# A change to a kernel

A Trainium2 kernel in Tile. Each change is traced through the code before it is run; then its result is given, and at the end why.

## The inputs

The reference program's inputs, by name, type and shape:

~~~text
x: float32 [3125, 256]
src: int32 [103125]
dst: int32 [103125]
edge_type_500: int32 [103125]
L0_gnn_mask_embed: float32 [256]
L0_gnn_Wl: float32 [3, 256, 256]
L0_gnn_Wr: float32 [3, 256, 256]
L0_gnn_b: float32 [3, 256]
L0_gnn_gamma: float32 [3, 256]
L0_gnn_beta: float32 [3, 256]
L0_gnn_rmean: float32 [3, 256]
L0_gnn_rvar: float32 [3, 256]
L0_ffn_gate_w: float32 [256, 16]
L0_ffn_gate_b: float32 [16]
L0_ffn_w1: float32 [16, 256, 512]
L0_ffn_b1: float32 [16, 512]
L0_ffn_w2: float32 [16, 512, 256]
L0_ffn_b2: float32 [16, 256]
L0_ffn_gamma: float32 [256]
L0_ffn_beta: float32 [256]
L1_gnn_relation_emb: float32 [500, 256]
L1_gnn_msg_w: float32 [4, 64, 64]
L1_gnn_msg_b: float32 [4, 64]
L1_gnn_upd_w: float32 [4, 64, 64]
L1_gnn_upd_b: float32 [4, 64]
L1_gnn_gate_w: float32 [1, 256]
L1_gnn_gate_b: float32 [1]
L1_ffn_Wr: float32 [256, 8]
L1_ffn_br: float32 [8]
L1_ffn_ln_g: float32 [8, 256]
L1_ffn_ln_b: float32 [8, 256]
L1_ffn_W1: float32 [8, 256, 1024]
L1_ffn_b1: float32 [8, 1024]
L1_ffn_W2: float32 [8, 1024, 256]
L1_ffn_b2: float32 [8, 256]
~~~

## The kernel

This version passes the check below. Parts that the changes do not touch are left out, as marked.

~~~python
import math
from contextlib import ExitStack
from itertools import islice
import concourse.bass as bass
import concourse.tile as tile
from concourse import mybir
from concourse._compat import with_exitstack
F32 = mybir.dt.float32
BF = mybir.dt.bfloat16
F16 = mybir.dt.float16
I32 = mybir.dt.int32
U32 = mybir.dt.uint32
# ... lines 13 to 16 left out
DRAM = bass.MemoryType.DRAM
P = 128
# ... lines 19 to 22 left out
ET = 806
D = 256
KD = D // P
NREL = 500
EPS = 1e-5
TOP = 2
WH = 20
NS = NB + 1
SP = 9
# ... lines 32 to 36 left out
    return bass.AP(tensor=ap.tensor, offset=ap.offset, ap=[[0, P], [1, n]])
@with_exitstack
def gnn_moe_kernel(
    ctx: ExitStack,
# ... lines 41 to 47 left out
):
    nc = tc.nc
    const = ctx.enter_context(tc.tile_pool(name="const", bufs=1))
    dram = ctx.enter_context(tc.tile_pool(name="dram", bufs=1, space=DRAM))
# ... lines 52 to 54 left out
    iota_p = const.tile([P, 1], F32, name="iota_p")
    nc.gpsimd.iota(iota_p, pattern=[[0, 1]], base=0, channel_multiplier=1,
                   allow_small_or_imprecise_dtypes=True)
    ident = const.tile([P, P], F32, name="ident")
    nc.vector.tensor_scalar(ident, iota_n, iota_p, None, op0=ALU.is_equal)
    before = const.tile([P, P], BF, name="before")
    nc.vector.tensor_scalar(before, iota_n, iota_p, None, op0=ALU.is_gt)
# ... lines 62 to 65 left out
    nc.vector.tensor_scalar(place_1, iota_p, 1.0, None, op0=ALU.add)
# ... lines 67 to 73 left out
    def layernorm(pool, src_of, dst_of, name):
# ... lines 75 to 83 left out
        for b in range(NB):
            nc.vector.tensor_scalar(dst_of(b), src_of(b), mv[:, b, 0:1], rstd[:, b:b + 1],
                                    op0=ALU.subtract, op1=ALU.mult)
    def transpose(dst, rows, psum, name, step=1):
        pt = psum.tile([P, KD, P], F32, name=name)
        for k in range(KD):
            cols = rows[:, k * P:(k + 1) * P] if step == 1 else rows[:, k:D:KD]
# ... lines 91 to 109 left out
    def normalize(pool, src, name):
# ... lines 111 to 117 left out
        rows = pool.tile([P, D], F32, name=name)
        nc.vector.tensor_scalar(rows, src, mv[:, 0:1], sd, op0=ALU.subtract, op1=ALU.mult)
        return rows
    graph = ctx.enter_context(ExitStack())
    edges = graph.enter_context(tc.tile_pool(name="edges", bufs=1))
    inv_dst = edges.tile([P, NB], F32, name="inv_dst")
    rs_dst = edges.tile([P, NB], F32, name="rs_dst")
    rs_src = edges.tile([P, NB], F32, name="rs_src")
    loops = edges.tile([1, 1], I32, name="loops")
    sound = edges.tile([P, 2], F32, name="sound")
    main_t = edges.tile([P, NB * NS], I32, name="main_t")
    main_d = edges.tile([P, NB, NS], F16, name="main_d")
    excess = edges.tile([P, NB, 3, NS], F16, name="excess")
    n_excess = edges.tile([P, NB], F32, name="n_excess")
    spill_s = edges.tile([P, NB, SP], I32, name="spill_s")
    spill_d = edges.tile([P, NB, SP], F16, name="spill_d")
    spill_t = edges.tile([P, NB, SP], I32, name="spill_t")
    def edge_ends(pool, *which):
        out = []
        for name, ap in which:
            out.append(pool.tile([P, ET], I32, name=f"{name}_i"))
            nc.sync.dma_start(out[-1], ap)
        return out
    def split(pool, ids, parts):
        for of, op, by, more in parts:
            part = pool.tile([P, ET], I32, name="part", bufs=1)
# ... lines 144 to 147 left out
        nc.scalar.activation(root, deg, AF.Sqrt)
        nc.vector.reciprocal(rs, root)
    def one_hot(pool, column, b, name="oh", bufs=8):
        oh = pool.tile([P, P], F32, name=name, bufs=bufs)
        nc.vector.tensor_scalar(oh, iota_n, column, float(-b * P), op0=ALU.subtract,
                                op1=ALU.is_equal)
        return oh
    def sum_all(width, fetch, column_of, scale, acc, work, psum, count):
        with tc.For_i(0, count, 1) as i:
            def column(a, dtype):
                c = work.tile([P, 1], dtype, name=f"far_column{dtype}", bufs=4)
                nc.vector.tensor_copy(c, a[:, bass.ds(i, 1)])
                return c
            rows = fetch(column)
            d = column(column_of, F32)
            for b in range(NB):
                oh = one_hot(work, d, b)
                ps = psum.tile([P, width], F32, name="ps", bufs=3)
                nc.tensor.matmul(ps, oh, rows, start=True, stop=True)
                if scale is None:
                    nc.vector.tensor_add(acc[:, b, :], ps, acc[:, b, :])
                else:
                    nc.vector.scalar_tensor_tensor(acc[:, b, :], ps, scale[:, b:b + 1],
                                                   acc[:, b, :], op0=ALU.mult, op1=ALU.add)
    def gather(pool, table, width, ids, name, bufs):
        rows = pool.tile([P, width], F32, name=name, bufs=bufs)
        nc.gpsimd.indirect_dma_start(out=rows, out_offset=None, in_=table,
                                     in_offset=bass.IndirectOffsetOnAxis(ap=ids, axis=0))
        return rows
    W = D + 1
# ... lines 178 to 184 stand in the diff
        nc.sync.dma_start(gw_sb, bcast(g1_gw, D))
# ... lines 186 to 192 stand in the diff
            dot = pre.tile([NR, 1], F32, name="dot", bufs=2)
            nc.vector.tensor_mul(prod, rel[:, g, :D].rearrange("p (k c) -> p k c", k=4),
                                 gw_sb[:NR, :].rearrange("p (c k) -> p k c", k=4))
            nc.vector.tensor_reduce(dot, prod, AX.XY, ALU.add)
# ... lines 197 to 203 stand in the diff
    stage = rel_ctx.enter_context(tc.tile_pool(name="rel_stage", bufs=4))
    landing = []
    def fetch_relations(n, after):
        for i in islice(next_r, n):
            g = of_group[i]
            rows = stage.tile([P, RG, W], F32, name="rel_rows")
            types = paced[:, g[0]:g[-1] + 1]
            nc.vector.scalar_tensor_tensor(
                types, after[:, :len(g)], 0, main_t[:, g[0]:g[-1] + 1],
# ... lines 213 to 219 stand in the diff
    def store_relations():
        if not landing:
            return
        i, rows = landing.pop()
        n = len(of_group[i])
        nc.sync.dma_start(r_seq[i], rows[:, :n, :].rearrange("p r w -> p (r w)"))
    cells = dram.tile([NB, P, NB * P], BF, name="cells")
    words = dram.tile([P, 6, ET], F16, name="edge_words")
    main_s = dram.tile([NB, NS, P], F16, name="main_s")
    f0_x = dram.tile([NP, D], F32, name="f0_x")
    f0_total = dram.tile([NP + TS, D], F32, name="f0_total")
    base = dram.tile([NP, D], F32, name="base")
    acc_d = dram.tile([NB, P, W], F32, name="acc_d")
    h = xs
    with ExitStack() as block:
        keep = block.enter_context(tc.tile_pool(name="g0_keep", bufs=1))
        ww = keep.tile([P, 3, KD, 2 * D], F32, name="ww")
        shift = keep.tile([P, 3 * D], F32, name="shift")
        raw_dst = keep.tile([P, NB], F32, name="raw_dst")
        rs_slow = keep.tile([P, NB], F32, name="rs_slow")
        fast = block.enter_context(ExitStack())
        rows_p = fast.enter_context(tc.tile_pool(name="g0_rows", bufs=1))
        part_hi = rows_p.tile([P, NB, 2, D], BF, name="part_hi")
        part_lo = rows_p.tile([P, NB, D + 2], BF, name="part_lo")
        own = rows_p.tile([P, NB, D], F32, name="own")
        work = fast.enter_context(tc.tile_pool(name="g0_work", bufs=2))
        def spread(b, layer, pt, g):
            hT = work.tile([P, KD, P], F32, name="hT")
            for k in range(KD):
                nc.tensor.transpose(pt[:, k * P:(k + 1) * P], h[:, b, k * P:(k + 1) * P], ident)
# ... lines 250 to 271 left out
        def finish(b, z, layer):
# ... lines 273 to 278 left out
            nc.vector.scalar_tensor_tensor(zt, z[:, :D], inv_dst[:, b:b + 1], own[:, b, :],
                                           op0=ALU.mult, op1=ALU.add)
# ... lines 281 to 283 left out
            else:
# ... lines 285 to 287 left out
                nc.vector.scalar_tensor_tensor(xs[:, b, :], zt, sound[:, 0:1], xt, op0=ALU.mult,
                                               op1=ALU.add)
            return zt
        with ExitStack() as first:
            one = first.enter_context(tc.tile_pool(name="g0_one", bufs=1))
            begin = one.tile([1, 2 * NB], I32, name="begin")
            with ExitStack() as prep:
                pre = prep.enter_context(tc.tile_pool(name="g0_pre", bufs=1))
                psum = prep.enter_context(tc.tile_pool(name="g0_preps", bufs=2, space=PSUM))
                ids = []
                for ap in (src, dst, etype):
                    ids.append(pre.tile([P, ET], I32, name="ids", bufs=2))
# ... lines 300 to 307 left out
                for name, ap in (("b", g0_b), ("gamma", g0_gamma), ("beta", g0_beta),
                                 ("rmean", g0_rmean), ("rvar", g0_rvar)):
                    bn[name] = pre.tile([P, 3 * D], F32, name=f"bn_{name}")
                    nc.scalar.dma_start(bn[name], bcast(ap, 3 * D))
                TF = 13
                first_i = pre.tile([ET // TF, TF], I32, name="first_i")
                nc.sync.dma_start(first_i, dst[0:1, :].rearrange("o (p k) -> (o p) k", k=TF))
                first_f = pre.tile([ET // TF, TF], F32, name="first_f")
                nc.vector.tensor_copy(first_f, first_i)
                nodes = pre.tile([ET // TF, 2 * NB, TF], F32, name="nodes")
                nc.gpsimd.iota(nodes, pattern=[[P // 2, 2 * NB], [0, TF]], base=0,
                               channel_multiplier=0, allow_small_or_imprecise_dtypes=True)
                nc.vector.tensor_tensor(
                    nodes, first_f[:, None, :].to_broadcast([ET // TF, 2 * NB, TF]), nodes,
                    op=ALU.is_lt)
                tiles_f = pre.tile([ET // TF, 2 * NB], F32, name="tiles_f")
                nc.vector.tensor_reduce(tiles_f, nodes, AX.X, ALU.add)
                ones_f = pre.tile([ET // TF, 1], F32, name="ones_f")
# ... lines 326 to 328 left out
                begin_f = pre.tile([1, 2 * NB], F32, name="begin_f")
                nc.vector.tensor_scalar(begin_f, n_before, -1.0, 0.0, op0=ALU.add, op1=ALU.max)
                nc.vector.tensor_scalar(begin, begin_f, float(ET - WH), None, op0=ALU.min)
                word = pre.tile([P, 6, ET], F16, name="word")
                key, s1, d1, et, at, cap = (word[:, i, :] for i in range(6))
                hi_s, hi_d = cap, et
                split(pre, ids[0], ((hi_s, ALU.logical_shift_right, 7, 0.0),
                                    (s1, ALU.bitwise_and, 127, 1.0)))
                split(pre, ids[1], ((hi_d, ALU.logical_shift_right, 7, 0.0),
                                    (key, ALU.logical_shift_right, 6, 0.0),
                                    (d1, ALU.bitwise_and, 63, 1.0)))
                nc.vector.scalar_tensor_tensor(key, key, 32.0, hi_s, op0=ALU.mult, op1=ALU.add)
# ... lines 341 to 357 left out
                layernorm(pre, lambda b: h[:, b, :], lambda b: h[:, b, :], "ln1")
# ... lines 359 to 375 left out
            NC = 2 * NB
            go_on = one.tile([P, NC, WS], F16, name="go_on")
            nc.gpsimd.memset(go_on, 1.0)
            nc.gpsimd.memset(go_on[:, :, :2], 0.0)
            member = [one.tile([P, NC, WS], F16, name=f"member{i}") for i in range(2)]
            for m in member:
                nc.gpsimd.memset(m[:, :, :2], 0.0)
            steps = first.enter_context(tc.tile_pool(name="g0_steps", bufs=2))
            psum = first.enter_context(tc.tile_pool(name="g0_ps1", bufs=1, space=PSUM))
# ... lines 385 to 390 left out
            def load(b):
                win = steps.tile([P, 6, 2, WH], F16, name="win", bufs=2)
                for half in range(2):
                    c = 2 * b + half
                    at_tile = nc.sync.value_load(begin[0:1, c:c + 1], min_val=0, max_val=ET - WH)
                    nc.sync.dma_start(win[:, :, half, :], words[:, :, bass.ds(at_tile, WH)])
                return win
            def rank(b, win):
# ... lines 399 to 402 left out
                nc.vector.tensor_scalar(kb, key, float(-64 * b), None, op0=ALU.add)
# ... lines 404 to 406 left out
                prior = psum.tile([P, NC, 4], F32, name="prior")
# ... lines 408 to 412 left out
                upto = steps.tile([P, NC, WS], F16, name="upto", bufs=1)
                nc.vector.tensor_tensor_scan(
                    upto.rearrange("p a t -> p (a t)"), go_on.rearrange("p a t -> p (a t)"),
                    m.rearrange("p a t -> p (a t)"), 0.0, op0=ALU.mult, op1=ALU.add)
                nc.vector.tensor_mul(upto[:, :, 2:], upto[:, :, 2:], m[:, :, 2:])
                upto_v = upto.rearrange("p (h c) t -> p h c t", h=2)
                place = psum.tile([P, 2, WH], F32, name="place")
                for sh in range(NB):
                    nc.tensor.matmul(place, ident_bf, upto_v[:, :, sh, 2:], start=sh == 0,
                                     stop=sh == NB - 1)
                ri = steps.tile([P, 2, WH], I32, name="ri")
                nc.vector.tensor_scalar(ri, place, -1.0, None, op0=ALU.add)
                qi = steps.tile([P, 2, WH], I32, name="qi")
                nc.vector.tensor_scalar(qi, ri, 7, 63, op0=ALU.logical_shift_right,
                                        op1=ALU.bitwise_and)
                slot = steps.tile([P, 2, WH], F16, name="slot")
                nc.vector.scalar_tensor_tensor(slot, qi, -128.0, ri, op0=ALU.mult, op1=ALU.add)
                nc.vector.tensor_scalar(slot[:, 1, :], slot[:, 1, :], -1.0, float(P - 1),
                                        op0=ALU.mult, op1=ALU.add)
# ... lines 432 to 434 left out
                nc.vector.scalar_tensor_tensor(to, over, 64.0, at, op0=ALU.mult, op1=ALU.add)
# ... lines 436 to 439 left out
            def permute(b, win, slot, to):
# ... lines 441 to 444 left out
                hit = steps.tile(all_of, F16, name="hit", bufs=1)
                nc.vector.tensor_tensor(
                    hit, two(to)[:, :, None, :].to_broadcast(all_of),
                    iota_tile[:, None, :, :].to_broadcast(all_of), op=ALU.is_equal)
                put = steps.tile([P, 2 * n, 3, NS, 2], F16, name="put")
                for i in range(3):
                    nc.vector.tensor_tensor(
                        put[:, :, i, :, :], hit,
                        two(win[:, 1 + i, :, :])[:, :, None, :].to_broadcast(all_of), op=ALU.mult)
                ends = psum.tile([P, 2, 3, NS], F32, name="ends")
                for half in range(2):
                    oh = one_hots(two(slot)[:, half * n:(half + 1) * n, :], n, iota_0, P,
                                  "oh_slot", n)
                    for t in range(WH):
                        nc.tensor.matmul(ends[:, half, :, :], oh[:, t // 2, :, t % 2],
                                         put[:, half * n + t // 2, :, :, t % 2],
                                         start=t == 0, stop=t == WH - 1)
                held = steps.tile([P, 3, NS, 2], F16, name="held")
                nc.scalar.activation(held, ends.rearrange("p h i t -> p i t h"), AF.Copy)
                for t in range(2):
                    nc.scalar.activation(held[:, :, b + t, 1], ends[:, 1, :, b + 1 - t], AF.Copy)
                return held
            def lay(b, held):
                free = steps.tile([P, NS], F16, name="free")
                nc.vector.tensor_scalar(free, held[:, 0, :, 0], 0.0, None, op0=ALU.is_equal)
                main = steps.tile([P, 3, NS], F16, name="main")
                nc.vector.tensor_tensor(main, held[:, :, :, 1],
                                        free[:, None, :].to_broadcast([P, 3, NS]), op=ALU.mult)
                nc.vector.tensor_sub(excess[:, b, :, :], held[:, :, :, 1], main)
# ... lines 474 to 480 stand in the diff
                nc.scalar.activation(rows_sb, rows, AF.Copy)
                nc.sync.dma_start(main_s[b], rows_sb)
            def build(b, held):
                cell = steps.tile([P, NB, P], BF, name="cell", bufs=2)
                for group in (range(0, 8), range(8, 16), range(16, NB)):
                    tiles = [t for sh in group for t in slot_tiles(b, sh)]
                    oh = [one_hots(held[:, i, tiles[0]:tiles[-1] + 1, :], len(tiles), iota_1p,
                                   width, f"oh_end{i}", 10) for i, width in enumerate((P, P // 2))]
                    for sh0 in range(group[0], group[-1] + 1, 4):
                        n = min(4, NB - sh0)
                        ps = psum.tile([P, 4, P], F32, name="block", bufs=2)
                        for sh in range(sh0, sh0 + n):
                            at_sh = slot_tiles(b, sh)
                            for half in range(2):
                                for t in at_sh:
                                    s_oh, d_oh = (o[:, t - tiles[0], :, half] for o in oh)
                                    nc.tensor.matmul(
                                        ps[:, sh - sh0, half * 64:(half + 1) * 64], s_oh, d_oh,
                                        start=t == at_sh[0], stop=t == at_sh[-1])
                        nc.scalar.activation(cell[:, sh0:sh0 + n, :], ps[:, :n, :], AF.Copy)
                nc.sync.dma_start(cells[b], cell.rearrange("p a q -> p (a q)"))
                return cell
            SB = -(-NB // 3)
            def words_of(held):
                return held.rearrange("p i t h -> p (i t h)").bitcast(I32)
            loaded, ranked, moved, built = {}, {}, {}, {}
            for i in range(NB + 3):
                if i < NB:
                    loaded[i] = load(i)
# ... lines 510 to 525 left out
                if 0 <= i - 3 < NB:
                    z = sums_of(i - 3, built.pop(i - 3), 0, psum)
                    done = finish(i - 3, z, 0)
                    if i > 3:
                        fetch_relations(1, done.bitcast(I32))
        with ExitStack() as flags:
            one = flags.enter_context(tc.tile_pool(name="g0_deg0", bufs=1))
            psum = flags.enter_context(tc.tile_pool(name="g0_ps0", bufs=1, space=PSUM))
# ... lines 534 to 537 left out
            row = one.tile([P, 1], F32, name="row")
# ... lines 539 to 543 left out
            nc.vector.tensor_scalar(sound[:, 0:1], some, float(ET * P), None, op0=ALU.is_equal)
            nc.vector.tensor_scalar(loops, sound[0:1, 0:1], 0.0, None, op0=ALU.is_equal)
        n_slow = nc.values_load(loops[0:1, 0:1], min_val=0, max_val=1)
        with ExitStack() as slow:
            one = slow.enter_context(tc.tile_pool(name="g0_slow", bufs=1))
            slow_work = slow.enter_context(tc.tile_pool(name="g0_slow_work", bufs=2))
            psum = slow.enter_context(tc.tile_pool(name="g0_slow_ps", bufs=2, space=PSUM))
            dst_f = one.tile([P, ET], F32, name="dst_f0")
            table = dram.tile([NP, D], F32, name="h_rows")
# ... lines 553 to 555 left out
            with tc.For_i(0, n_slow, 1):
# ... lines 557 to 563 left out
                ends = []
                for name, ids in (("d", dst_i), ("s", src_i)):
                    ends.append([one.tile([P, ET], F32, name=f"{part}_{name}")
                                 for part in ("hi", "lo")])
                    split(one, ids, ((ends[-1][0], ALU.logical_shift_right, 7, 0.0),
                                     (ends[-1][1], ALU.bitwise_and, 127, 0.0)))
                nc.vector.memset(deg, 0.0)
                with tc.For_i(0, ET, 1) as i:
                    for e in range(2):
                        oh = []
                        for part, n in zip(ends[e], (NB, P)):
# ... lines 575 to 586 left out
                for layer in range(3):
                    nc.sync.dma_start(table_v, h)
                    nc.vector.memset(acc, 0.0)
                    sum_all(D, lambda column: gather(slow_work, table, D, column(src_i, I32), "rows", 3),
                            dst_f, None, acc, slow_work, psum, ET)
                    for b in range(NB):
                        mean = slow_work.tile([P, D], F32, name="mean")
                        nc.vector.tensor_scalar(mean, acc[:, b, :], inv_dst[:, b:b + 1], None,
                                                op0=ALU.mult)
                        z = psum.tile([P, D], F32, name="ps", bufs=3)
                        for half, rows in enumerate((mean, h[:, b, :])):
                            rT = slow_work.tile([P, KD, P], F32, name="rT")
                            transpose(rT, rows, psum, "pt")
# ... lines 600 to 612 left out
        with ExitStack() as later:
            load = later.enter_context(tc.tile_pool(name="g0_load", bufs=4))
            psum = later.enter_context(tc.tile_pool(name="g0_ps2", bufs=2, space=PSUM))
            one = later.enter_context(tc.tile_pool(name="g0_deg", bufs=1))
# ... lines 617 to 625 left out
            pk = later.enter_context(tc.tile_pool(name="g0_pack", bufs=2))
            spill_tile = one.tile([P, NB, NS], F16, name="spill_tile")
            spill_slot = one.tile([P, NB, NS], F16, name="spill_slot")
            def places(b, psum):
# ... lines 630 to 635 left out
                nc.vector.tensor_tensor_scan(upto, ones[:, :NS], n[:, 1, :], 0.0, op0=ALU.mult,
# ... lines 637 to 639 left out
                ri = pk.tile([P, NS], I32, name="ri")
                nc.vector.tensor_tensor(ri, upto, n[:, 0, :], op=ALU.add)
                qi = pk.tile([P, NS], I32, name="qi")
                nc.vector.tensor_scalar(qi, ri, 7, None, op0=ALU.logical_shift_right)
                nc.vector.scalar_tensor_tensor(spill_slot[:, b, :], qi, -128.0, ri, op0=ALU.mult,
                                               op1=ALU.add)
                nc.vector.scalar_tensor_tensor(spill_tile[:, b, :], valid, -64.0, qi, op0=ALU.mult,
                                               op1=ALU.add)
                return qi
            def pack(b, psum):
                def two(a):
                    return a.rearrange("p (t two) -> p t two", two=2)
                to, slot = spill_tile[:, b, :], spill_slot[:, b, :]
                d1 = pk.tile([P, NS], F16, name="d1")
                nc.vector.tensor_scalar(d1, excess[:, b, 1, :], 64.0, None, op0=ALU.add)
                all_of = [P, NS // 2, SP, 2]
                hit = pk.tile(all_of, F16, name="hit")
                nc.vector.tensor_tensor(hit, two(to)[:, :, None, :].to_broadcast(all_of),
                                        iota_sp[:, None, :, :].to_broadcast(all_of),
                                        op=ALU.is_equal)
                put = pk.tile([P, NS // 2, 4, SP, 2], F16, name="put")
                for i, ids in enumerate((excess[:, b, 0, :], d1, excess[:, b, 2, :], columns)):
                    nc.vector.tensor_tensor(put[:, :, i, :, :], hit,
                                            two(ids)[:, :, None, :].to_broadcast(all_of),
                                            op=ALU.mult)
                oh = pk.tile([P, NS // 2, P, 2], BF, name="oh_spill")
                nc.vector.tensor_tensor(
                    oh, two(slot)[:, :, None, :].to_broadcast([P, NS // 2, P, 2]),
                    iota_0[:, None, :, :].to_broadcast([P, NS // 2, P, 2]), op=ALU.is_equal)
                yield
                ends = psum.tile([P, 4, SP], F32, name="spill_ends", bufs=1)
                for t in range(NS):
                    nc.tensor.matmul(ends, oh[:, t // 2, :, t % 2], put[:, t // 2, :, :, t % 2],
# ... lines 673 to 679 stand in the diff
                nc.vector.scalar_tensor_tensor(past, past, 128.0, ends[:, 0, :], op0=ALU.mult,
                                               op1=ALU.add)
                nc.vector.tensor_scalar(spill_s[:, b, :], past, -1.0, 0.0, op0=ALU.add, op1=ALU.max)
            zeros = one.tile([P, W], F32, name="zeros")
            nc.gpsimd.memset(zeros, 0.0)
            nc.scalar.dma_start(acc_d.rearrange("b p w -> p b w"),
                                zeros[:, None, :].to_broadcast([P, NB, W]))
            deg = one.tile([P, NB], F32, name="deg_src")
            nc.vector.memset(deg, 0.0)
            def load_cell(b):
                cell = load.tile([P, NB, P], BF, name="cell2")
                nc.sync.dma_start(cell.rearrange("p a q -> p (a q)"), cells[b])
                return cell
            def ahead_of(load_of, n):
                loads = {}
                for b in range(NB + n):
                    if b < NB:
                        loads[b] = load_of(b)
                    if b >= n:
                        yield loads.pop(b - n)
            def spread_later(b, layer):
                spread(b, layer, psum.tile([P, D], F32, name="pt"),
                       psum.tile([P, 2 * D], F32, name="g"))
            for b in range(NB):
                spread_later(b, 1)
            for b, cell in enumerate(ahead_of(load_cell, 2)):
                z = sums_of(b, cell, 1, psum,
                            {12: lambda: fetch_relations(1, places(b, psum))})
                d = work.tile([P, NB], F32, name="some_src")
                nc.vector.tensor_reduce(d, cell, AX.X, ALU.add)
                nc.vector.tensor_add(deg, deg, d)
                done = finish(b, z, 1)
                fetch_relations(1, done.bitcast(I32))
            gate = gate_of(one, f0_gw, f0_gb, 16)
            packs = [pack(b, psum) for b in range(NB)]
            rows = {}
            def chosen(b):
                rT = pk.tile([P, KD, P], F32, name="rT")
                pt = psum.tile([P, D], F32, name="pt")
                normed = rows.pop(b)
# ... lines 720 to 725 left out
                fetch_relations(1, top_v[:, b, :].bitcast(I32))
# ... lines 727 to 730 left out
            for b, cell in enumerate(ahead_of(load_cell, 2)):
# ... lines 732 to 736 left out
                fetch_relations(1, done.bitcast(I32))
                rows[b] = normalize(pk, xs[:, b, :], "f0_rows")
                for table in (f0_x, f0_total):
                    nc.sync.dma_start(table[b * P:(b + 1) * P, :], rows[b])
                if b == 0:
                    for i in range(TS // P):
                        nc.sync.dma_start(f0_total[NP + i * P:NP + (i + 1) * P, :], rows[b])
# ... lines 744 to 750 left out
            nc.vector.scalar_tensor_tensor(rs_src, rs_src, sound[:, 0:1], rs_slow, op0=ALU.mult,
# ... lines 752 to 754 left out
            nc.vector.tensor_scalar(full, full, float(SP * P), None, op0=ALU.is_le)
# ... lines 756 to 759 left out
    def moe(tag, n_exp, hidden, b1, w1, w2, b2, act, ln, x_rows, total, usual,
# ... lines 761 to 764 left out
        with ExitStack() as block:
            keep = block.enter_context(tc.tile_pool(name=f"{tag}_keep", bufs=1))
            tok_g = keep.tile([P, nq], I32, name="tok_g")
            tok_s = keep.tile([P, nq], I32, name="tok_s")
            wt_q = keep.tile([P, nq], F32, name="wt_q")
            exp_i = keep.tile([1, nt], I32, name="exp_i")
            more = keep.tile([1, 1], I32, name="more_tiles")
# ... lines 772 to 776 left out
            with ExitStack() as route:
                one = route.enter_context(tc.tile_pool(name=f"{tag}_one", bufs=1))
                work = route.enter_context(tc.tile_pool(name=f"{tag}_rwork", bufs=3))
                psum = route.enter_context(tc.tile_pool(name=f"{tag}_rps", bufs=2, space=PSUM))
# ... lines 781 to 810 left out
                nc.vector.tensor_scalar(token_here, iota_p, float(N - (NB - 1) * P), None,
                                        op0=ALU.is_lt)
                for c in range(TOP):
                    nc.vector.tensor_scalar(chose[c][:, :, NB - 1], chose[c][:, :, NB - 1],
                                            token_here, None, op0=ALU.mult)
# ... lines 816 to 825 left out
                nc.vector.tensor_tensor_scan(
                    upto.rearrange("p e b -> p (e b)"), go_on.rearrange("p e b -> p (e b)"),
                    n_of.rearrange("p e b -> p (e b)"), 0.0, op0=ALU.mult, op1=ALU.add)
                tiles_i = one.tile([P, n_exp], I32, name="tiles_i")
                nc.vector.tensor_scalar(tiles_i, upto[:, :, NB - 1], float(TS - 1), None, op0=ALU.add)
# ... lines 831 to 834 left out
                nc.vector.tensor_tensor_scan(end, ones[:, :n_exp], tiles, 0.0, op0=ALU.mult,
# ... lines 836 to 838 left out
                nc.vector.tensor_scalar(start, start, float(TS), None, op0=ALU.mult)
                at = one.tile([P, n_exp, NB], F32, name="at")
# ... lines 841 to 850 left out
                nc.vector.tensor_scalar(behind, token_here, -float(nq * P), float(nq * P),
                                        op0=ALU.mult, op1=ALU.add)
                nc.vector.tensor_scalar(slot_f[:, :, NB - 1], slot_f[:, :, NB - 1], behind, None,
                                        op0=ALU.add)
                slot_i = one.tile([P, TOP, NB], I32, name="slot_i")
                nc.vector.tensor_copy(slot_i, slot_f)
                part = one.tile([P, TOP, NB], I32, name="part")
                slot_hi = one.tile([P, TOP, NB], F32, name="slot_hi")
                slot_lo = one.tile([P, TOP, NB], F32, name="slot_lo")
                for of, op, by in ((slot_hi, ALU.logical_shift_right, 7),
                                   (slot_lo, ALU.bitwise_and, 127)):
# ... lines 862 to 867 left out
                for c in range(TOP):
# ... lines 869 to 874 left out
                    for i, what in enumerate((token, wt[:, c, :])):
                        nc.vector.tensor_tensor(put[:, :, i, :], hit,
                                                what[:, :, None].to_broadcast(all_of),
                                                op=ALU.mult)
# ... lines 879 to 889 left out
                nc.vector.scalar_tensor_tensor(none, pq[:, 0, :], 0.0,
                                               spare.rearrange("p t h -> p (t h)"),
                                               op0=ALU.is_equal, op1=ALU.mult)
# ... lines 893 to 901 left out
                nc.vector.tensor_scalar(exp_t, exp_t, float(n_exp - 1), None, op0=ALU.min)
                nc.vector.tensor_copy(exp_i, exp_t[0:1, :])
                nc.vector.tensor_scalar(more, end[0:1, n_exp - 1:n_exp], float(usual), None,
                                        op0=ALU.is_gt)
                row_i = one.tile([3 * 32, 1], I32, name="row_i")
                nc.vector.tensor_copy(row_i, iota_p[:3 * 32, :])
                nc.vector.tensor_scalar(row_i, row_i, 31, None, op0=ALU.bitwise_and)
                row = one.tile([3 * 32, 1], F32, name="row")
# ... lines 910 to 923 left out
            with ExitStack() as run:
                wpool = run.enter_context(tc.tile_pool(name=f"{tag}_w", bufs=3))
                work = run.enter_context(tc.tile_pool(name=f"{tag}_work", bufs=3))
                psum = run.enter_context(tc.tile_pool(name=f"{tag}_ps", bufs=2, space=PSUM))
                ahead = {}
                def fetch(t):
                    ahead[t] = [gather(work, x_rows, D, tok_g[:, q:q + 1], "xt", 8)
                                for q in range(t * (TS // P), (t + 1) * (TS // P))]
                def expert_tile(t):
# ... lines 933 to 945 left out
                    for k in range(KD):
                        if ln is None:
                            nc.vector.tensor_copy(xT[:, k, :], pt[:, k, :])
                        else:
                            nc.vector.tensor_scalar(xT[:, k, :], pt[:, k, :],
                                                    ln_t[:, 0, k, t:t + 1], ln_t[:, 1, k, t:t + 1],
                                                    op0=ALU.mult, op1=ALU.add)
# ... lines 953 to 968 left out
                    for half in range(TS // P):
                        q = t * (TS // P) + half
                        of = slice(half * P, (half + 1) * P)
                        py = psum.tile([P, D], F32, name="py")
# ... lines 973 to 978 left out
                        nc.vector.tensor_scalar(y, py, wt_q[:, q:q + 1], None, op0=ALU.mult)
                        st = nc.gpsimd.indirect_dma_start(
                            out=total, in_=y, in_offset=None,
                            out_offset=bass.IndirectOffsetOnAxis(ap=tok_s[:, q:q + 1], axis=0),
                            compute_op=ALU.add)
                        if half:
                            tc.declare_no_dep(st.ins, group=f"{tag}_add{t}", reason="other rows")
# ... lines 986 to 1001 left out
    with ExitStack() as block:
        keep = block.enter_context(tc.tile_pool(name="f0_tokens", bufs=1))
        beta = keep.tile([P, D], F32, name="beta")
        nc.scalar.dma_start(beta, bcast(f0_beta, D))
        fetch_relations(10, top_v[:, NB - 1, :].bitcast(I32))
        moe("f0", 16, 512, f0_b1, f0_w1, f0_w2, f0_b2, AF.Relu, None, f0_x, f0_total, 34,
            lambda t: t < NB and nc.vector.tensor_add(xs[:, t, :], xs[:, t, :], beta))
        fetch_relations(len(of_group), beta.bitcast(I32))
        store_relations()
    rel_ctx.close()
    h_rows = dram.tile([NP, W], F32, name="hc_rows")
    f1_x = dram.tile([NP, D], F32, name="f1_x")
    f1_total = dram.tile([NP + TS, D], F32, name="f1_total")
    with ExitStack() as block:
        keep = block.enter_context(tc.tile_pool(name="g1_keep", bufs=1))
        h = keep.tile([P, NB, D], F32, name="hc")
        part = keep.tile([P, NB, 3, W + 1], BF, name="hc_part")
        rs_main = keep.tile([P, NB], F32, name="rs_main")
        nc.vector.tensor_scalar(rs_main, rs_dst, sound[:, 1:2], None, op0=ALU.mult)
# ... lines 1021 to 1027 left out
        with ExitStack() as prep:
            pre = prep.enter_context(tc.tile_pool(name="g1_pre", bufs=1))
# ... lines 1030 to 1033 left out
            for kern, w, name in ((km, g1_mwt, "mw"), (ku, g1_uwt, "uw")):
                w_sb = pre.tile([P, 4, 64], F32, name=name)
# ... lines 1036 to 1038 left out
                for bo in range(4):
                    for bi in range(4):
                        i, sign = blades[bo][bi]
                        k, half = divmod(bi, 2)
                        rows = slice(half * 64, (half + 1) * 64)
                        nc.vector.tensor_scalar(kern[rows, k, bo * 64:(bo + 1) * 64],
                                                w_sb[rows, i, :], float(sign), None, op0=ALU.mult)
            G = 5
            gamma = pre.tile([P, D], F32, name="gamma")
            nc.scalar.dma_start(gamma, bcast(f0_gamma, D))
            def stats(rows_of, name):
                mv = pre.tile([P, G, 2], F32, name=f"{name}_mv", bufs=2)
                for i in range(G):
                    st = pre.tile([P, 6], F32, name=f"{name}_st", bufs=4)
                    nc.vector.bn_stats(st, rows_of(i))
                    nc.vector.bn_aggr(mv[:, i, :], st)
                rstd = pre.tile([P, G], F32, name=f"{name}_rstd", bufs=2)
# ... lines 1056 to 1058 left out
            def end_ffn(b0, xl):
                mv, rstd = stats(lambda i: xl[:, i, :], "ln3")
                for i in range(G):
                    nc.vector.scalar_tensor_tensor(xl[:, i, :], xl[:, i, :], mv[:, i, 0:1], gamma,
                                                   op0=ALU.subtract, op1=ALU.mult)
                    nc.vector.scalar_tensor_tensor(xs[:, b0 + i, :], xl[:, i, :],
                                                   rstd[:, i:i + 1], xs[:, b0 + i, :],
                                                   op0=ALU.mult, op1=ALU.add)
            def start_clifford(b0):
                mv, rstd = stats(lambda i: xs[:, b0 + i, :], "ln4")
                away = pre.tile([P, G], F32, name="away", bufs=2)
                nc.vector.scalar_tensor_tensor(away, mv[:, :, 0], -1.0, rstd, op0=ALU.mult,
                                               op1=ALU.mult)
                for i in range(G):
                    b = b0 + i
                    nc.scalar.activation(h[:, b, :], xs[:, b, :], AF.Identity,
                                         scale=rstd[:, i:i + 1], bias=away[:, i:i + 1])
                    hs = pre.tile([P, W], F32, name="hs", bufs=4)
                    nc.scalar.activation(hs[:, :D], h[:, b, :], AF.Copy, scale=rs_src[:, b:b + 1])
                    nc.vector.tensor_copy(hs[:, D:W], rs_src[:, b:b + 1])
                    nc.sync.dma_start(h_rows[b * P:(b + 1) * P, :], hs)
                    nc.scalar.activation(part[:, b, 0, :W], hs, AF.Copy)
                    rest = pre.tile([P, W], F32, name="hs_rest", bufs=4)
                    nc.vector.tensor_sub(rest, hs, part[:, b, 0, :W])
                    nc.scalar.activation(part[:, b, 1, :W], rest, AF.Copy)
                    nc.vector.tensor_sub(part[:, b, 2, :W], rest, part[:, b, 1, :W])
            for b0 in range(0, NB + G, G):
                if b0 < NB:
                    xl = pre.tile([P, G, D], F32, name="xl", bufs=3)
                    nc.scalar.dma_start(xl, bucket_rows(f0_total, b0, G))
                    end_ffn(b0, xl)
                if b0 > 0:
                    start_clifford(b0 - G)
        with ExitStack() as slow:
            one = slow.enter_context(tc.tile_pool(name="g1_slow", bufs=1))
            work = slow.enter_context(tc.tile_pool(name="g1_slow_work", bufs=3))
            psum = slow.enter_context(tc.tile_pool(name="g1_slow_ps", bufs=1, space=PSUM))
            with tc.For_i(0, n_slow, 1):
# ... lines 1097 to 1107 stand in the diff
                nc.sync.dma_start(acc_d.rearrange("b p w -> p b w"), acc)
        with ExitStack() as run:
            work = run.enter_context(tc.tile_pool(name="g1_work", bufs=2))
            psum = run.enter_context(tc.tile_pool(name="g1_ps", bufs=1, space=PSUM))
            def end_of(b, ps):
                more = work.tile([P, W], F32, name="more")
                nc.sync.dma_start(more, acc_d[b])
                g = work.tile([P, W], F32, name="g")
                nc.vector.scalar_tensor_tensor(g, ps, rs_main[:, b:b + 1], more,
                                               op0=ALU.mult, op1=ALU.add)
                yield
                gT = work.tile([P, KD, P], F32, name="gT")
                transpose(gT, g, psum, "pt")
                yield
                pa = psum.tile([P, D], F32, name="pa")
                for k in range(KD):
                    nc.tensor.matmul(pa, gT[:, k, :], km[:, k, :], start=k == 0, stop=k == KD - 1)
                u = work.tile([P, D], F32, name="u")
                nc.vector.scalar_tensor_tensor(u, mb, g[:, D:W], h[:, b, :],
                                               op0=ALU.mult, op1=ALU.add)
                nc.vector.tensor_add(u, pa, u)
                yield
                uT = work.tile([P, KD, P], F32, name="uT")
                transpose(uT, u, psum, "pt")
                yield
                po = psum.tile([P, D], F32, name="pa")
                for k in range(KD):
                    nc.tensor.matmul(po, uT[:, k, :], ku[:, k, :], start=k == 0, stop=k == KD - 1)
                o = work.tile([P, D], F32, name="o")
                nc.vector.tensor_add(o, po, ub)
# ... lines 1138 to 1143 left out
                rows = normalize(work, xs[:, b, :], "f1_rows")
                yield
                rT = work.tile([P, KD, P], F32, name="gT")
                transpose(rT, rows, psum, "pt")
                again = normalize(work, rows, "f1_again")
# ... lines 1149 to 1158 left out
                s_oh = work.tile([P, NS, P], BF, name="s_oh")
                nc.vector.tensor_scalar(s_oh.rearrange("p t q -> p (t q)"), s_row, place_1, None,
                                        op0=ALU.is_equal)
                return s_oh
            def drops(ids):
                n = ids.shape[1]
                d_oh = work.tile([P, DG, P], F32, name="d_oh", bufs=4)
                nc.vector.tensor_tensor(d_oh[:, :n, :], ids[:, :, None].to_broadcast([P, n, P]),
                                        iota_1[:, None, :].to_broadcast([P, n, P]),
                                        op=ALU.is_equal)
                return d_oh
            def relation(m):
                if m % (RC * RG) == 0:
                    held[0] = work.tile([P, RC, RG, W], F32, name="rg_seq", bufs=4)
                    first_g = m // RG
                    for i, g in enumerate(of_group[first_g:first_g + RC]):
                        nc.sync.dma_start(
                            held[0][:, i, :len(g), :].rearrange("p r w -> p (r w)"),
                            r_seq[first_g + i])
                return held[0][:, m // RG % RC, m % RG, :]
            def summands():
                for b in range(NB):
                    s_oh = picks(b)
                    order = sorted([((t + 0.5) / NS, 0, t) for t in range(NS)] +
                                   [((t + 0.4) / SP, 1, t) for t in range(SP)])
                    d_oh = {}
                    for n, (_, spilled, t) in enumerate(order):
                        ids = spill_d[:, b, :] if spilled else main_d[:, b, :]
                        if t % DG == 0:
                            d_oh[spilled] = drops(ids[:, t:min(t + DG, ids.shape[1])])
# ... lines 1189 to 1195 stand in the diff
                            for i in (2, 1, 0):
                                nc.tensor.matmul(hg, s_oh[:, t, :], part[:, sh, i, :W],
                                                 start=i == 2, stop=i == 0)
                            rg = relation(b * NS + t)
                        nc.vector.tensor_mul(prod, hg, rg)
                        yield (b, prod, d_oh[spilled][:, t % DG, :], n == 0,
                               n == len(order) - 1)
            ahead, ends, ps = [], None, {}
            def add(b, prod, d_oh, is_first, is_last):
                if is_first:
                    ps[b] = psum.tile([P, W], F32, name="ps", bufs=2)
                nc.tensor.matmul(ps[b], d_oh, prod, start=is_first, stop=is_last)
                return end_of(b, ps.pop(b)) if is_last else None
            n = 0
            for summand in summands():
                ahead.append(summand)
                if len(ahead) > 2:
                    ends = add(*ahead.pop(0)) or ends
                    n += 1
                    if ends is not None and n % 3 == 0:
                        next(ends, None)
            for summand in ahead:
                ends = add(*summand) or ends
            for _ in ends:
                pass
    graph.close()
    moe("f1", 8, 1024, f1_b1, f1_w1, f1_w2, f1_b2, AF.Gelu, (f1_lng, f1_lnb), f1_x, f1_total, 29)
    nc.sync.dma_start(out, f1_total[:N, :])
_INS = [
    "x", "src", "dst", "edge_type_500",
# ... lines 1226 to 1234 left out
def _laid_out(name, a):
# ... lines 1236 to 1239 left out
    elif name in ("src", "dst", "edge_type_500"):
        fill = 0 if name == "edge_type_500" else NP - 1
        a = np.concatenate([a, np.full(ET * P - E, fill, a.dtype)]).reshape(ET, P).T
# ... lines 1243 to 1245 left out
def kernel(**inputs):
# ... lines 1247 to 1250 left out
    for name in _INS:
        a = _laid_out(name, inputs[name])
        arrays[f"in_{name}_dram"] = a
        args.append(nc.dram_tensor(f"in_{name}_dram", a.shape, mybir.dt.from_np(a.dtype),
                                   kind="ExternalInput").ap())
    args.append(nc.dram_tensor("out_0_dram", (N, D), F32, kind="ExternalOutput").ap())
# ... lines 1257 to 1260 left out
~~~

## The check

Each version is built for the chip and then run in the instruction-level simulator with its race detector on. The run must end, and the outputs must be finite and agree with the reference within bounds. A version can fail by a data race, a semaphore race, a deadlock, NaN or inf, wrong values, a read of memory that it has not written, or a refusal by the build. The simulator fills memory that was never written with NaN and refuses most reads of bytes that still belong to an earlier tile. Tile gives a tile its slot at its first write; tiles of one tag take their slots in the order in which the code first writes them, while other ready work may be reordered; a deadlock over slots is found when the kernel is built. The race detector takes semaphore waits and drains, with what follows from them, as order. Queue order serves between TensorE's matmuls and transposes, except in the row-tile case below; on another engine it does not order a compute instruction's write after an earlier compute instruction's read, whatever the distance. It also counts as data races, when nothing orders them, two engines on one PSUM bank and 32-partition quadrant, reads included; two matmuls from different row tiles of one tiling mode into one bank and quadrant; and two Pool instructions in which different Q7 cores both read or both write the same 16 partitions, the cores being counted from each operand's start partition. A wait on an engine's compute instruction covers its earlier compute instructions. Most reads of SBUF or PSUM bytes last written under another tensor's name are refused, padding included.

## Change 1, to the kernel above

~~~diff
--- before.py
+++ after.py
@@ -178,7 +178,10 @@
     RG = 3
     NM = NB * NS
     of_group = [range(t, min(t + RG, NM)) for t in range(0, NM, RG)]
-    r_rows = dram.tile([NREL, W], F32, name="r_rows")
+    NC, WIDE = 4, 384
+    r_rows = dram.tile([NC * NREL, WIDE], F32, name="r_rows")
+    r_flat = r_rows.rearrange("r (w o) -> (r w) o", o=1)
+    copy_of = edges.tile([P, 1], F32, name="copy_of")
     r_seq = [dram.tile([P, len(g) * W], F32, name=f"r_seq{i}") for i, g in enumerate(of_group)]
     with tc.tile_pool(name="rel_pre", bufs=1) as pre:
         gw_sb = pre.tile([P, D], F32, name="gate_w")
@@ -186,7 +189,8 @@
         gb_sb = pre.tile([P, 1], F32, name="gate_b")
         nc.sync.dma_start(gb_sb, bcast(g1_gb, 1))
         NR = NREL // 4
-        rel = pre.tile([NR, 4, W], F32, name="rel")
+        rel = pre.tile([NR, 4, WIDE], F32, name="rel")
+        nc.gpsimd.memset(rel[:, :, W:], 0.0)
         nc.sync.dma_start(rel[:, :, :D], g1_rel.rearrange("(g p) d -> p g d", p=NR))
         for g in range(4):
             prod = pre.tile([NR, 4, 64], F32, name="prod", bufs=2)
@@ -197,7 +201,13 @@
             nc.scalar.activation(rel[:, g, D:W], dot, AF.Sigmoid, bias=gb_sb[:NR, :])
             nc.vector.tensor_scalar(rel[:, g, :D], rel[:, g, :D], rel[:, g, D:W], None,
                                     op0=ALU.mult)
-        nc.sync.dma_start(r_rows.rearrange("(g p) d -> p g d", p=NR), rel)
+        for i in range(NC):
+            nc.sync.dma_start(r_rows[i * NREL:(i + 1) * NREL, :].rearrange("(g p) d -> p g d", p=NR),
+                              rel)
+        place = pre.tile([P, 1], I32, name="place")
+        nc.vector.tensor_copy(place, iota_p)
+        nc.vector.tensor_scalar(place, place, NC - 1, None, op0=ALU.bitwise_and)
+        nc.vector.tensor_scalar(copy_of, place, float(NREL), None, op0=ALU.mult)
     next_r = iter(range(len(of_group)))
     rel_ctx = ctx.enter_context(ExitStack())
     paced = rel_ctx.enter_context(tc.tile_pool(name="paced", bufs=1)).tile([P, NM], I32, name="paced")
@@ -213,7 +223,7 @@
                 op0=ALU.bitwise_and, op1=ALU.bitwise_or)
             for j, t in enumerate(g):
                 nc.gpsimd.indirect_dma_start(
-                    out=rows[:, j, :], out_offset=None, in_=r_rows,
+                    out=rows[:, j, :], out_offset=None, in_=r_flat,
                     in_offset=bass.IndirectOffsetOnAxis(ap=types[:, j:j + 1], axis=0))
             store_relations()
             landing.append((i, rows))
@@ -474,7 +484,8 @@
                 nc.vector.tensor_add(main, main, held[:, :, :, 0])
                 nc.vector.scalar_tensor_tensor(main_d[:, b, :], free, 64.0, main[:, 1, :],
                                                op0=ALU.mult, op1=ALU.add)
-                nc.vector.tensor_copy(main_t[:, b * NS:(b + 1) * NS], main[:, 2, :])
+                nc.vector.tensor_scalar(main_t[:, b * NS:(b + 1) * NS], main[:, 2, :], copy_of,
+                                        float(WIDE), op0=ALU.add, op1=ALU.mult)
                 rows = psum.tile([NS, P], F32, name="rows")
                 nc.tensor.matmul(rows, main[:, 0, :], ident_bf, start=True, stop=True)
                 rows_sb = steps.tile([NS, P], F16, name="rows_sb")
@@ -673,7 +684,8 @@
                                      start=t == 0, stop=t == NS - 1)
                 yield
                 nc.vector.tensor_copy(spill_d[:, b, :], ends[:, 1, :])
-                nc.vector.tensor_copy(spill_t[:, b, :], ends[:, 2, :])
+                nc.vector.tensor_scalar(spill_t[:, b, :], ends[:, 2, :], copy_of, float(WIDE),
+                                        op0=ALU.add, op1=ALU.mult)
                 past = pk.tile([P, SP], F32, name="past")
                 nc.vector.tensor_scalar(past, ends[:, 3, :], float(b), None, op0=ALU.is_gt)
                 nc.vector.tensor_sub(past, ends[:, 3, :], past)
@@ -1097,11 +1109,13 @@
                 src_i, dst_i, et_i = edge_ends(one, ("src", src), ("dst", dst), ("et", etype))
                 dst_f = one.tile([P, ET], F32, name="dst_f")
                 nc.vector.tensor_copy(dst_f, dst_i)
+                at_i = one.tile([P, ET], I32, name="at_i")
+                nc.vector.tensor_scalar(at_i, et_i, float(WIDE), None, op0=ALU.mult)
                 acc = one.tile([P, NB, W], F32, name="accc")
                 nc.vector.memset(acc, 0.0)
                 def both(column):
                     hg = gather(work, h_rows, W, column(src_i, I32), "hg", 3)
-                    rg = gather(work, r_rows, W, column(et_i, I32), "rg", 3)
+                    rg = gather(work, r_flat, W, column(at_i, I32), "rg", 3)
                     nc.vector.tensor_mul(hg, hg, rg)
                     return hg
                 sum_all(W, both, dst_f, rs_dst, acc, work, psum, ET)
@@ -1189,7 +1203,7 @@
                         prod = work.tile([P, W], F32, name="prod", bufs=4)
                         if spilled:
                             hg = gather(work, h_rows, W, spill_s[:, b, t:t + 1], "hg", 6)
-                            rg = gather(work, r_rows, W, spill_t[:, b, t:t + 1], "rg", 6)
+                            rg = gather(work, r_flat, W, spill_t[:, b, t:t + 1], "rg", 6)
                         else:
                             sh = t - (t > b)
                             hg = psum.tile([P, W], F32, name="hg_ps", bufs=3)
~~~

### Trace

1. Hunks in order.
 - @178: `r_rows` becomes a DRAM tile of [2000, 384], with `NC, WIDE = 4, 384`. New are the view `r_flat` of [768000, 1] and `copy_of` [P, 1] F32 in `edges`.
 - @186: `rel` grows from [125, 4, 257] to [125, 4, 384], and a Pool memset covers columns 257 to 383.
 - @197: four stores replace one. `place` (I32) and `copy_of` are computed.
 - @213: the relation gather reads `r_flat`.
 - @474: `main_t` becomes (type + copy_of) * 384.
 - @673: `spill_t` gets the same form, from PSUM `ends`.
 - @1097: `at_i` [P, 806] I32 is added in `g1_slow`, and that gather reads `r_flat`.
 - @1189: the spill gather reads `r_flat`.

2. Does the name `NC` collide? `NC = 4` is used in `range(NC)`, in `place` and in the shape of `r_rows`. Later `NC = 2 * NB` rebinds the same function local, inside the g0 block. All new uses execute earlier. `rank`, which uses `NC` in `[P, NC, 4]` and `[P, NC, WS]`, is only called after the rebinding, so it sees 2 * NB. The line `NC = 2 * NB` closes the question. `place` in `rank` is local to `rank`, and the new one lives in `pre`.

3. Is every byte of `rel` written before the stores? Columns 0 to 255 come from the load `rel[:, :, :D]`, column 256 from the Sigmoid activation into `rel[:, g, D:W]`, and columns 257 to 383 from `nc.gpsimd.memset(rel[:, :, W:], 0.0)`. All four g are covered by the loop and all 125 partitions by the tile shape. The stores name `rel` whole, so Tile waits for the memset, the activation and the multiply. The memset starts at partition 0 in SBUF, which Pool may write, and touches no byte of the load.

4. The stores. For i = 0, rows 0 to 499 go through "(g p) d -> p g d" with p = 125, so row g*125 + p receives `rel[p, g, :]`. For i = 1 the rows are 500 to 999, and for i = 3 they are 1500 to 1999. The 2000 rows of 384 are filled completely, each run being 1536 contiguous bytes. The destinations are disjoint, so order between the four does not matter. The source partition is dim 0 of `rel`.

5. `copy_of`. `place` is the F32 partition number converted to I32, then ANDed with 3, then multiplied by 500.0 into F32. The in-place integer AND has the same operand form as the printed `row_i` line. Partition 0 gives 0, partition 1 gives 500, partition 66 gives 66 & 3 = 2 and so 1000, and partition 127 gives 1500. `copy_of` is in `edges`, which is released by `graph.close()` after the last use.

6. Are the new index values exact? The Trainium skill's VectorE page says arithmetic is fp32 internally and exact for integers only below 2^24. The largest is (499 + 1500) * 384 = 767616, well below 16777216. Input `main[:, 2, :]` is F16 and types up to 499 are exact there; the product is never stored in F16, since the outputs `main_t` and `spill_t` are I32. An empty slot of type 0 gives copy_of * 384, which is a real row.

7. Operand legality at @474 and @673: one tensor input, one [P, 1] F32 pointer scalar and one fp32 immediate, the same form as `one_hot`. `ends[:, 2, :]` is the only PSUM tensor input and the output is in SBUF. All operands start at partition 0. `ends` was already read by VectorE at this point, so no new engine touches that bank.

8. Does the pacing instruction damage larger values? `types` is (after AND 0) OR `main_t`, on I32 views. The skill's page on scalar operands states that bit-vector mode passes raw bits and is exact on the 32-bit lane. 767616 therefore passes unchanged, and the dependence on `main_t` is kept by the same operand.

9. Does the gather address the right floats? Earlier, `in_=r_rows` of [500, 257] with axis 0 scaled an index by 257. Now `in_=r_flat` has rows of one element, so an index scales by 1. Partition 1, type 7 gives index 507 * 384 = 194688, the first element of row 507, which is copy 1 of relation 7. The destination has 257 elements per partition, so elements 194688 to 194944 should be taken. The worst case ends at 767616 + 256 = 767872, below 768000. That the run length follows the destination, and not the one-element row of the source view, rests on the builder; the Trainium skill does not say. The printed lines show nothing that contradicts it, though this is the least certain place.

10. Do the gathers wait for all four copies? `r_flat` is a rearranged view of the same tile `r_rows`, so the bytes keep one name. Here a gather may start in any of the four copies, and Tile tracks the four stores to that tensor as writers whose completion each gather waits for.

11. Slow path: `at_i` is `et_i` * 384, at most 191616, and uses copy 0 only. `column(at_i, I32)` copies one column; 191616 survives the multiply's fp32 pass. `at_i` is written inside the loop body before `sum_all` runs. The `far_column` tags, one per dtype, still get two I32 columns and one F32 column per trip, against 4 slots per tag, so no new slot cycle arises.

12. Consumers of the old form: the printed readers of `main_t` and `spill_t` are `fetch_relations` and the spill gather, and both moved to `r_flat`. `r_rows` is no longer gathered directly. Lines left out cannot be checked for another reader.

13. Space: `rel` grows 2032 bytes per partition in a pool closed before the graph work, `at_i` takes 3224 bytes in a short-lived pool, and `copy_of` is a few bytes. The totals cannot be formed from the printed lines. No PSUM tile changes.

14. Weighing: indices, coverage of writes, exactness and lifetimes all hold. The riskiest new access is the 257-element gather through the [768000, 1] view. `r_flat = r_rows.rearrange("r (w o) -> (r w) o", o=1)` makes the element-scaled indices match it, and step 4's stores fill every byte. Should it fail, a refusal by the build over the shapes is likeliest. The forecast is a pass.

Verdict before the run: it passes the check (chance of passing: 77 in 100).

### Result

The version passed the check. It also gave the right result on a Trainium2 chip.

## Why change 1 passed

A near version was refused by the build:

~~~text
AssertionError: indirect_dma_start: the indexed AP [[384, 2000], [1, 257]] (in_ when in_offset is given, out when out_offset is given) must be contiguous. The chip reads each indexed row at base + index * (product of the sizes after the offset axis) and ignores the AP's strides. Index a contiguous view instead, for example flatten the tensor and multiply the indices by the real row stride.
  line 1267, in kernel: gnn_moe_kernel(tc, *args)
  line 519, in gnn_moe_kernel: ranked[i] = rank(i, loaded[i])
  line 446, in rank: fetch_relations(1, qi.rearrange("p h t -> p (h t)"))
  line 223, in fetch_relations: nc.gpsimd.indirect_dma_start(
~~~

From that version to this one:

~~~diff
--- before.py
+++ after.py
@@ -181,5 +181,6 @@
     NC, WIDE = 4, 384
     r_rows = dram.tile([NC * NREL, WIDE], F32, name="r_rows")
-    copy_of = ctx.enter_context(tc.tile_pool(name="copies", bufs=1)).tile([P, 1], F32, name="copy_of")
+    r_flat = r_rows.rearrange("r (w o) -> (r w) o", o=1)
+    copy_of = edges.tile([P, 1], F32, name="copy_of")
     r_seq = [dram.tile([P, len(g) * W], F32, name=f"r_seq{i}") for i, g in enumerate(of_group)]
     with tc.tile_pool(name="rel_pre", bufs=1) as pre:
@@ -189,5 +190,6 @@
         nc.sync.dma_start(gb_sb, bcast(g1_gb, 1))
         NR = NREL // 4
-        rel = pre.tile([NR, 4, W], F32, name="rel")
+        rel = pre.tile([NR, 4, WIDE], F32, name="rel")
+        nc.gpsimd.memset(rel[:, :, W:], 0.0)
         nc.sync.dma_start(rel[:, :, :D], g1_rel.rearrange("(g p) d -> p g d", p=NR))
         for g in range(4):
@@ -201,5 +203,5 @@
                                     op0=ALU.mult)
         for i in range(NC):
-            nc.sync.dma_start(r_rows[i * NREL:(i + 1) * NREL, :W].rearrange("(g p) d -> p g d", p=NR),
+            nc.sync.dma_start(r_rows[i * NREL:(i + 1) * NREL, :].rearrange("(g p) d -> p g d", p=NR),
                               rel)
         place = pre.tile([P, 1], I32, name="place")
@@ -222,5 +224,5 @@
             for j, t in enumerate(g):
                 nc.gpsimd.indirect_dma_start(
-                    out=rows[:, j, :], out_offset=None, in_=r_rows[:, :W],
+                    out=rows[:, j, :], out_offset=None, in_=r_flat,
                     in_offset=bass.IndirectOffsetOnAxis(ap=types[:, j:j + 1], axis=0))
             store_relations()
@@ -484,5 +486,5 @@
                                                op0=ALU.mult, op1=ALU.add)
                 nc.vector.tensor_scalar(main_t[:, b * NS:(b + 1) * NS], main[:, 2, :], copy_of,
-                                        None, op0=ALU.add)
+                                        float(WIDE), op0=ALU.add, op1=ALU.mult)
                 rows = psum.tile([NS, P], F32, name="rows")
                 nc.tensor.matmul(rows, main[:, 0, :], ident_bf, start=True, stop=True)
@@ -683,5 +685,6 @@
                 yield
                 nc.vector.tensor_copy(spill_d[:, b, :], ends[:, 1, :])
-                nc.vector.tensor_scalar(spill_t[:, b, :], ends[:, 2, :], copy_of, None, op0=ALU.add)
+                nc.vector.tensor_scalar(spill_t[:, b, :], ends[:, 2, :], copy_of, float(WIDE),
+                                        op0=ALU.add, op1=ALU.mult)
                 past = pk.tile([P, SP], F32, name="past")
                 nc.vector.tensor_scalar(past, ends[:, 3, :], float(b), None, op0=ALU.is_gt)
@@ -1107,9 +1110,11 @@
                 dst_f = one.tile([P, ET], F32, name="dst_f")
                 nc.vector.tensor_copy(dst_f, dst_i)
+                at_i = one.tile([P, ET], I32, name="at_i")
+                nc.vector.tensor_scalar(at_i, et_i, float(WIDE), None, op0=ALU.mult)
                 acc = one.tile([P, NB, W], F32, name="accc")
                 nc.vector.memset(acc, 0.0)
                 def both(column):
                     hg = gather(work, h_rows, W, column(src_i, I32), "hg", 3)
-                    rg = gather(work, r_rows[:, :W], W, column(et_i, I32), "rg", 3)
+                    rg = gather(work, r_flat, W, column(at_i, I32), "rg", 3)
                     nc.vector.tensor_mul(hg, hg, rg)
                     return hg
@@ -1199,5 +1204,5 @@
                         if spilled:
                             hg = gather(work, h_rows, W, spill_s[:, b, t:t + 1], "hg", 6)
-                            rg = gather(work, r_rows[:, :W], W, spill_t[:, b, t:t + 1], "rg", 6)
+                            rg = gather(work, r_flat, W, spill_t[:, b, t:t + 1], "rg", 6)
                         else:
                             sh = t - (t > b)
~~~

The easiest place to break is the pitch of the gathered row. `r_rows` is [2000, 384], but only W = 257 floats of a row are wanted.

The near version passed `in_=r_rows[:, :W]`, and the build refused it: the indexed AP [[384, 2000], [1, 257]] "must be contiguous". By the message, the chip reads at base + index * (product of the sizes after the offset axis) and ignores strides. Index 507 would then start at 507 * 257 = 130299 instead of 507 * 384 = 194688. That shift was not run.

Here `r_flat = r_rows.rearrange("r (w o) -> (r w) o", o=1)` is contiguous and its product is 1, so an index counts floats. The pitch moves into the data: `float(WIDE), op0=ALU.add, op1=ALU.mult` for `main_t` and `spill_t`, and `at_i` for the slow loop. All three gathers read `r_flat`. The largest index is 1999 * 384 = 767616, below 2^24, where the VectorE page calls fp32 integers exact. The last float read is 767872, below 768000.

The stores now send all 384 columns of `rel`, and `nc.gpsimd.memset(rel[:, :, W:], 0.0)` writes the columns that nothing else fills.

The trace in hindsight. The forecast was right. Step 9 decided it: an index into `r_flat` scales by 1, so indices multiplied by 384 land on row starts, and the largest read ends inside the view. Steps 3, 4 and 6 support it with full writes and exact indices.



Step 9 left one guess open, that the run length follows the 257-element destination. The pass in the simulator and the right result on the chip settle it for this kernel. Steps 12 and 13 rested on left-out lines, for other readers and for the space total; the build and the passing run settle both.

To carry over. When the rows of a table read by an indirect DMA are padded, check that the indexed view is contiguous and that every index producer carries the real pitch for that view. Check too that the index stays below 2^24 where VectorE computes it, and that the padding is written before it is stored.
